# A change to a kernel

A Trainium2 kernel in raw Bass. Each change is traced through the code before it is run; then its result is given, and at the end why.

## The inputs

From the reference program:

~~~python
kernel_name = 'mk_adj_resnorm_d2_adj_r2_05a495'
~~~

The reference program's inputs, by name, type and shape:

~~~text
x: float32 [64, 128, 128]
adj: float32 [128, 128]
L0_gnn_Wg0: float32 [128, 128]
L0_gnn_bg0: float32 [128]
L0_gnn_Wg1: float32 [128, 128]
L0_gnn_bg1: float32 [128]
L0_gnn_Wih: float32 [4, 512, 128]
L0_gnn_Whh: float32 [4, 512, 128]
L0_gnn_bih: float32 [4, 512]
L0_gnn_bhh: float32 [4, 512]
L1_gnn_W1: float32 [256, 128]
L1_gnn_b1: float32 [256]
L1_gnn_g1: float32 [256]
L1_gnn_be1: float32 [256]
L1_gnn_W2: float32 [128, 256]
L1_gnn_b2: float32 [128]
L1_gnn_g2: float32 [128]
L1_gnn_be2: float32 [128]
~~~

## The kernel

This version passes the check below. Parts that the changes do not touch are left out, as marked.

~~~python
import concourse.bass as bass
from concourse import mybir
from concourse.alu_op_type import AluOpType as ALU
from contextlib import ExitStack
F32 = mybir.dt.float32
F32R = mybir.dt.float32r
ACT = mybir.ActivationFunctionType
AX = mybir.AxisListType
B, T, D = 64, 128, 128
HID = 256
HALVES = HID // D
GATES = 4
I, F, G, O = range(GATES)
SKIPS = 4
NB = 4
COLS = NB * T
SLOTS = 2
CHUNKS = B // NB
EPS = 1e-5
FUNCS = {I: ACT.Sigmoid, F: ACT.Sigmoid, G: ACT.Tanh, O: ACT.Sigmoid}
ROW_BIH, ROW_BHH = 0, SKIPS * GATES
ROW_BG0 = 2 * SKIPS * GATES
# ... lines 23 to 28 left out
NROWS = ROW_BE2 + 1
def lstm_plan(p):
    windows = T // p
    per_chunk = 8 if windows % 16 == 0 else 7
    return per_chunk, windows // (per_chunk * SLOTS)
def gates_of(step):
    return [I, G, O] if step == 0 else [I, G, F, O]
def need(engine, counter, value):
    if not (isinstance(value, int) and value <= 0):
        engine.wait_ge(counter, value)
def at_chunk(j, stage):
    c = j - stage
    return None if isinstance(c, int) and not 0 <= c < CHUNKS else c
def pipelined(engine, lag, unroll, iteration):
    first = -(-(lag + SLOTS) // unroll) * unroll
    for j in range(first):
        iteration(j, j % unroll)
    with engine.Fori(first, CHUNKS - unroll + 1, unroll) as j:
        for n in range(unroll):
            iteration(j + n, n)
    for j in range(CHUNKS, CHUNKS + lag):
        iteration(j, j % unroll)
def written_out(engine, lag, unroll, iteration):
    for j in range(CHUNKS + lag):
        iteration(j, j % unroll)
def build(nc, x, adj, Wg0, bg0, Wg1, bg1, Wih, Whh, bih, bhh, W1, b1, g1, be1, W2, b2, g2, be2, out):
# ... lines 55 to 57 left out
    with kept:
        def sb(name, shape, dt=F32, where=kept):
            return where.enter_context(nc.sbuf_tensor(name, shape, dt))
        def sem(name):
            return kept.enter_context(nc.semaphore(name))
# ... lines 63 to 70 left out
        bank = [kept.enter_context(nc.psum_tensor(f"bank{n}", [128, COLS], F32)) for n in range(8)]
        lstm_mem = ExitStack()
        w_hi = [[sb(f"w_hi{p}{k}", [128, GATES, D], F32R, lstm_mem) for k in range(1 if p == 0 else 2)] for p in range(SKIPS)]
        w_lo = [[sb(f"w_lo{p}{k}", [128, GATES, D], F32R, lstm_mem) for k in range(1 if p == 0 else 2)] for p in range(SKIPS)]
        gnn_mem = ExitStack()
        first_gnn(nc, sb, sem, gnn_mem, bank, x_v, adj, Wg0, bg0, Wg1, bg1, Wih, Whh, bih, bhh, W1, b1, g1, be1,
# ... lines 77 to 81 left out
def first_gnn(nc, sb, sem, mem, bank, x_v, adj, Wg0, bg0, Wg1, bg1, Wih, Whh, bih, bhh, W1, b1, g1, be1,
# ... lines 83 to 85 left out
    NG = len(P1_GATES)
    def tile(name, shape, dt=F32):
        return sb(name, shape, dt, mem)
# ... lines 89 to 104 left out
    GROUPS = [(0, 0)] + [(p, k) for p in range(1, SKIPS) for k in range(2)]
# ... lines 106 to 131 left out
    x_in = [sem(f"x_in{k}") for k in range(SLOTS)]
    agg_made, agg_out = sem("agg_made"), sem("agg_out")
    pre1_made, pre1_out = sem("pre1_made"), sem("pre1_out")
    h1_out = sem("h1_out")
# ... lines 136 to 140 left out
    P_ADJ, P_ROWS, P_W, P_HAT, P_LSTM = 1, 2, 3, 4, 5
    LATE = {CHUNKS + k: (1 + 2 * k, 2 + 2 * k) for k in range(len(GROUPS) // 2)}
    def group_bank(n):
        return agg_bank if n and n % 2 == 0 else spare
    def by_gate(ap):
        return ap.rearrange("p (g d) -> p g d", g=GATES)
    def load_lstm_weights(engine, n):
        p, k = GROUPS[n]
        engine.dma_start(w_nat[n][:, :, :], (Wih, Whh)[k][p].rearrange("(g h) d -> h g d", g=GATES)).then_inc(w_in[n], 16)
    VECTORS = ((ROW_BIH, bih.rearrange("p (g h) -> (p g) h", g=GATES), SKIPS * GATES),
# ... lines 151 to 154 left out
    VECTORS_BY_ACT = 4
    def load_vector(engine, n, counter):
        row, v, size = VECTORS[n]
        engine.dma_start(rows[row:row + size, :], v).then_inc(counter, 16)
    with nc.Block() as block:
        @block.sync
        def _(sp):
            def load_x(k):
                sp.dma_start(xs[k][:, :, :], x_v[:, k * NB:(k + 1) * NB, :]).then_inc(x_in[k], 16)
            sp.dma_start(adj_sb[:, :], adj).then_inc(adj_in, 16)
            load_x(0)
            sp.dma_start(bg1_row[:, :], bg1.rearrange("(o d) -> o d", o=1)).then_inc(wg_in, 16)
            sp.dma_start(wg0[:, :], Wg0).then_inc(wg_in, 16)
            sp.dma_start(wg1[:, :], Wg1).then_inc(wg_in, 16)
            load_x(1)
            load_lstm_weights(sp, 0)
            with sp.Fori(SLOTS, CHUNKS - SLOTS + 1, SLOTS) as c:
                for k in range(SLOTS):
                    sp.wait_ge(agg_made, c + (k - SLOTS + 1))
                    sp.dma_start(xs[k][:, :, :], x_v[:, bass.ds((c + k) * NB, NB), :]).then_inc(x_in[k], 16)
        @block.gpsimd
        def _(pool):
            nc.gpsimd.memset(ident[:, :], 0.0).then_inc(ident_zero, 1)
            nc.gpsimd.memset(ones[:, :], 1.0).then_inc(ones_made, 1)
            pool.wait_ge(ident_zero, 1)
            nc.gpsimd.affine_select(out=ident[:, :], in_=ident[:, :], compare_op=ALU.not_equal, fill=1.0, base=0,
                                    pattern=[[-1, 128]], channel_multiplier=1).then_inc(ident_made, 1)
            for n in range(VECTORS_BY_ACT, len(VECTORS)):
                load_vector(pool, n, rows_by_pool)
            pool.dma_start(w1_nat[:, :, :], W1.rearrange("(n h) d -> h n d", n=HALVES)).then_inc(small_in, 16)
            pool.dma_start(w2_nat[:, :, :], W2.rearrange("o (n h) -> o n h", n=HALVES)).then_inc(small_in, 16)
            for n in range(1, len(GROUPS)):
                load_lstm_weights(pool, n)
        @block.tensor
        def _(pe):
            def weight_group(n):
                pe.wait_ge(w_in[n], 16)
                need(pe, prep_lo, n - 1)
                for g in range(GATES):
                    last = nc.tensor.transpose(group_bank(n)[:, g * D:(g + 1) * D], w_nat[n][:, g, :], ident[:, :])
                last.then_inc(prep_made, 1)
# ... lines 196 to 224 left out
            def iteration(j, n):
                c, k = at_chunk(j, CELL), (n - CELL) % SLOTS
                if c is not None:
                    need(pe, gates_out, c * NG)
                    pe.wait_ge(h2_lo_out, c + 1)
                    for g in P1_GATES:
                        ps = gate_bank[g][:, :]
                        nc.tensor.matmul(ps, w_hi[0][0][:, g, :], h2_hi[k][:, :], start=True, stop=False)
                        nc.tensor.matmul(ps, w_hi[0][0][:, g, :], h2_lo[k][:, :], start=False, stop=False)
                        nc.tensor.matmul(ps, w_lo[0][0][:, g, :], h2_hi[k][:, :], start=False, stop=True).then_inc(gates_made, 1)
                c = at_chunk(j, H2)
                if c is not None:
                    pe.wait_ge(z2_out, c + 1)
                    need(pe, h2_lo_out, c)
                    for b in range(NB):
                        last = nc.tensor.matmul(h2_bank[:, b * T:(b + 1) * T], z2[:, b, :], adjT[:, :], start=True, stop=True)
# ... lines 241 to 252 left out
                if c is not None:
                    pe.wait_ge(x_in[n % SLOTS], (c - n % SLOTS) * (16 // SLOTS) + 16)
                    for b in range(NB):
                        last = nc.tensor.matmul(agg_bank[:, b * T:(b + 1) * T], xs[n % SLOTS][:, b, :], adjT[:, :], start=True, stop=True)
                    last.then_inc(agg_made, 1)
                if isinstance(j, int):
                    early(j)
# ... lines 260 to 263 left out
        def _(act):
            for n in range(VECTORS_BY_ACT):
                load_vector(act, n, rows_by_act)
            def weight_group(n):
                p, k = GROUPS[n]
                act.wait_ge(prep_made, P_LSTM + n)
                nc.scalar.copy(w_hi[p][k][:, :, :], by_gate(group_bank(n)[:, :])).then_inc(prep_hi, 1)
            def early(j):
                if j == 0:
                    act.wait_ge(dve_prep, 5)
                    nc.scalar.activation(degs[:, 6:7], degs[:, 4:5], ACT.Sqrt).then_inc(root_out, 1)
                if j == 1:
                    act.wait_ge(prep_made, P_W)
                    nc.scalar.copy(w1T[:, :, :], bank[2][:, 0:2 * D].rearrange("p (n d) -> p n d", n=HALVES))
                    nc.scalar.copy(w2T[:, :, :], bank[2][:, 2 * D:4 * D].rearrange("p (n d) -> p n d", n=HALVES)).then_inc(act_prep, 1)
                if j == 2:
                    weight_group(0)
            act.wait_ge(prep_made, P_ADJ)
            nc.scalar.copy(adjT[:, :], bank[0][:, 0:T]).then_inc(act_prep, 1)
            nc.scalar.copy(bg1_all[:, 0, :], bank[0][:, 128:256])
            nc.scalar.copy(a_normT[:, :], bank[0][:, 256:384]).then_inc(act_prep, 1)
            def iteration(j, n):
                lstm = at_chunk(j, CELL)
                if lstm is not None:
                    need(act, state_made, lstm)
                    for k, g in enumerate(P1_GATES):
                        act.wait_ge(gates_made, lstm * NG + (k + 1))
                        nc.scalar.activation(gate[g][:, :], gate_bank[g][:, :], FUNCS[g],
                                             bias=gate_bias[:, g:g + 1]).then_inc(gates_out, 1)
                c, k = at_chunk(j, H2), (n - H2) % SLOTS
                if c is not None:
                    act.wait_ge(h2_made, c + 1)
                    nc.scalar.activation(h2_hi[k][:, :], h2_bank[:, :], ACT.Relu).then_inc(h2_hi_out, 1)
                c = at_chunk(j, H1)
                if c is not None:
                    act.wait_ge(pre1_out, c + 1)
                    nc.scalar.activation(h1[:, :, :], pre1[:, :, :], ACT.Relu).then_inc(h1_out, 1)
                if lstm is not None:
                    act.wait_ge(cell_made, lstm + 1)
                    nc.scalar.activation(cell_tanh[:, :], cell[:, :], ACT.Tanh).then_inc(tanh_out, 1)
                c = at_chunk(j, AGG)
                if c is not None:
                    act.wait_ge(agg_made, c + 1)
                    nc.scalar.copy(agg[:, :], agg_bank[:, :]).then_inc(agg_out, 1)
                if isinstance(j, int):
                    early(j)
                    for n in LATE.get(j, ()):
                        weight_group(n)
            pipelined(act, CELL, SLOTS, iteration)
        @block.vector
        def _(dve):
            done = [0]
            def step(ins):
                done[0] += 1
                ins.then_inc(dve_prep, 1)
                dve.wait_ge(dve_prep, done[0])
            def weight_group(n):
                p, k = GROUPS[n]
                dve.wait_ge(prep_hi, n + 1)
                nc.vector.tensor_tensor(w_lo[p][k][:, :, :], by_gate(group_bank(n)[:, :]), w_hi[p][k][:, :, :].bitcast(F32),
                                        ALU.subtract).then_inc(prep_lo, 1)
            def early(j):
                if j == 0:
                    dve.wait_ge(root_out, 1)
                    step(nc.vector.reciprocal(degs[:, 5:6], degs[:, 6:7]))
                    step(nc.vector.tensor_scalar(a_half[:, :], a_norm[:, :], degs[:, 5:6], None, ALU.mult))
                    dve.wait_ge(prep_made, P_ROWS)
                    step(nc.vector.tensor_copy(cols[:, :], bank[1][:, 0:NROWS]))
                    nc.vector.tensor_tensor(gate_bias[:, :], cols[:, ROW_BIH:ROW_BHH], cols[:, ROW_BHH:ROW_BG0], ALU.add)
                    nc.vector.tensor_scalar(agg_bias[:, 0, :], bank[1][:, 128:256], cols[:, ROW_BG0:ROW_BG0 + 1], None,
                                            ALU.mult).then_inc(bias_made, 1)
# ... lines 335 to 341 left out
            dve.wait_ge(ident_made, 1)
            step(nc.vector.tensor_tensor(a_norm[:, :], adj_sb[:, :], ident[:, :], ALU.add))
            step(nc.vector.tensor_tensor(a_diag[:, :], a_norm[:, :], ident[:, :], ALU.mult))
            nc.vector.reduce_sum(degs[:, 0:1], a_norm[:, :], AX.X)
            nc.vector.reduce_sum(degs[:, 2:3], a_diag[:, :], AX.X)
            dve.wait_ge(act_prep, 2)
            step(nc.vector.reduce_sum(degs[:, 1:2], a_normT[:, :], AX.X))
            step(nc.vector.tensor_tensor(degs[:, 3:4], degs[:, 0:1], degs[:, 1:2], ALU.add))
            step(nc.vector.tensor_tensor(degs[:, 4:5], degs[:, 3:4], degs[:, 2:3], ALU.subtract))
            def iteration(j, n):
# ... lines 352 to 356 left out
                if c is not None:
                    dve.wait_ge(pre1_made, c + 1)
                    need(dve, h1_out, c)
                    nc.vector.tensor_tensor(pre1[:, :, :], h1_bank[:, :].rearrange("p (b t) -> p b t", b=NB),
                                            agg_bias[:, :, :].to_broadcast([128, NB, T]), ALU.add).then_inc(pre1_out, 1)
                c = at_chunk(j, Z2)
                if c is not None:
                    dve.wait_ge(z2_made, c + 1)
                    nc.vector.tensor_tensor(z2[:, :, :], z2_bank[:, :].rearrange("p (b t) -> p b t", b=NB),
                                            bg1_all[:, :, :].to_broadcast([128, NB, D]), ALU.add).then_inc(z2_out, 1)
                c, k = at_chunk(j, H2), (n - H2) % SLOTS
                if c is not None:
# ... lines 369 to 387 left out
def lstms(nc, sb, sem, mem, bank, H_hi, H_lo, gate_bias, w_hi, w_lo):
# ... lines 389 to 403 left out
    START = GATES
# ... lines 405 to 411 left out
    def positions(buf, i, p, per_chunk, x, step):
        first = i * (SLOTS * per_chunk) + x * per_chunk
        grouped = buf[:, 0:T // p * p, :].rearrange("d (w s) b -> d w s b", s=p)
        return grouped[:, bass.ds(first, per_chunk), step, :]
    def earlier(i, p):
        covered, read = (SLOTS * lstm_plan(q)[0] * q for q in (p - 1, p))
        return i * (read // covered) + -(-read // covered)
    with nc.Block() as block:
        @block.gpsimd
        def _(pool):
            for counters in (gates_made, gates_out, cell_made, tanh_out, state_out, forgot, split):
                for x in range(SLOTS):
                    pool.sem_inc(counters[x], START)
        @block.tensor
        def _(pe):
            for p, per_chunk, iters, at, per in plan:
                n = per_chunk * B
                with pe.Fori(0, iters) as i:
                    if p > 2:
                        _, _, _, at0, per0 = plan[p - 3]
                        for y in range(SLOTS):
                            pe.wait_ge(state_out[y], earlier(i, p) * per0["steps"] + at0["steps"])
                    gate_no = 0
                    for step in range(p):
                        gates = gates_of(step)
                        before = gates_of(step - 1 if step > 0 else p - 1)
                        for x in range(SLOTS):
                            in_hi = positions(H_hi, i, p, per_chunk, x, step)
                            in_lo = positions(H_lo, i, p, per_chunk, x, step)
                            for g in gates:
                                ps = bank[x * GATES + g][:, 0:n]
                                if g in before:
                                    pe.wait_ge(gates_out[x], i * per["gates"] + (
                                        at["gates"] + gate_no - len(before) + before.index(g) + 1))
                                nc.tensor.matmul(ps, w_hi[p - 1][0][:, g, :], in_hi, start=True, stop=False)
                                nc.tensor.matmul(ps, w_hi[p - 1][0][:, g, :], in_lo, start=False, stop=False)
                                last = nc.tensor.matmul(ps, w_lo[p - 1][0][:, g, :], in_hi, start=False, stop=step == 0)
                                if step == 0:
                                    last.then_inc(gates_made[x], 1)
                        if step > 0:
                            for x in range(SLOTS):
                                pe.wait_ge(state_out[x], i * per["steps"] + (at["steps"] + step))
                                for g in gates:
                                    ps = bank[x * GATES + g][:, 0:n]
                                    nc.tensor.matmul(ps, w_hi[p - 1][1][:, g, :], state_hi[x][:, 0:n], start=False, stop=False)
                                    nc.tensor.matmul(ps, w_hi[p - 1][1][:, g, :], state_lo[x][:, 0:n], start=False, stop=False)
                                    nc.tensor.matmul(ps, w_lo[p - 1][1][:, g, :], state_hi[x][:, 0:n],
                                                     start=False, stop=True).then_inc(gates_made[x], 1)
                        gate_no += len(gates)
        @block.scalar
        def _(act):
            for p, per_chunk, iters, at, per in plan:
                n = per_chunk * B
                def gate_functions(i, x, step, gate_no, which):
                    for k in which:
                        g, j = gates_of(step)[k], (p - 1) * GATES + gates_of(step)[k]
                        act.wait_ge(gates_made[x], i * per["gates"] + (at["gates"] + gate_no + k + 1))
                        nc.scalar.activation(act_sb[x][g][:, 0:n], bank[x * GATES + g][:, 0:n], FUNCS[g],
                                             bias=gate_bias[:, j:j + 1]).then_inc(gates_out[x], 1)
                def tanh_of_cell(i, x, step):
                    act.wait_ge(cell_made[x], i * per["steps"] + (at["steps"] + step + 1))
                    nc.scalar.activation(cell_tanh[x][:, 0:n], cell[x][:, 0:n], ACT.Tanh).then_inc(tanh_out[x], 1)
                with act.Fori(0, iters) as i:
                    gate_no = 0
                    for step in range(p):
                        count = len(gates_of(step))
                        for x in range(SLOTS):
                            if step == 0:
                                act.wait_ge(split[x], i * (2 * per["steps"]) + (2 * (at["steps"] - START) + START - 1))
                            gate_functions(i, x, step, gate_no, range(2))
                            if x > 0:
                                tanh_of_cell(i, x - 1, step)
                            gate_functions(i, x, step, gate_no, range(2, count))
                        tanh_of_cell(i, SLOTS - 1, step)
                        gate_no += count
        @block.vector
        def _(dve):
            base_forgot = START
            for p, per_chunk, iters, at, per in plan:
                n = per_chunk * B
                per_forgot = 2 * (p - 1)
                def cell_input(i, x, step, gate_no):
                    gate = act_sb[x]
                    dve.wait_ge(gates_out[x], i * per["gates"] + (at["gates"] + gate_no + 2))
                    target, counter = (cell[x], cell_made[x]) if step == 0 else (cell_in[x], forgot[x])
                    nc.vector.tensor_tensor(target[:, 0:n], gate[I][:, 0:n], gate[G][:, 0:n], ALU.mult).then_inc(counter, 1)
                def cell_update(i, x, step, gate_no):
                    gate = act_sb[x]
                    dve.wait_ge(gates_out[x], i * per["gates"] + (at["gates"] + gate_no + 3))
                    nc.vector.tensor_tensor(cell[x][:, 0:n], gate[F][:, 0:n], cell[x][:, 0:n], ALU.mult).then_inc(forgot[x], 1)
                    dve.wait_ge(forgot[x], i * per_forgot + (base_forgot + 2 * step))
                    nc.vector.tensor_tensor(cell[x][:, 0:n], cell[x][:, 0:n], cell_in[x][:, 0:n], ALU.add).then_inc(cell_made[x], 1)
                def new_state(i, x, step, gate_no):
                    dve.wait_ge(gates_out[x], i * per["gates"] + (at["gates"] + gate_no + len(gates_of(step))))
                    dve.wait_ge(tanh_out[x], i * per["steps"] + (at["steps"] + step + 1))
                    nc.vector.tensor_tensor(state[x][:, 0:n], act_sb[x][O][:, 0:n], cell_tanh[x][:, 0:n],
                                            ALU.mult).then_inc(split[x], 1)
                def split_state(i, x, step):
                    if step == p - 1:
                        to_hi = positions(H_hi, i, p, per_chunk, x, step)
                        to_lo = positions(H_lo, i, p, per_chunk, x, step)
                        st = state[x][:, 0:n].rearrange("p (w b) -> p w b", b=B)
                    else:
                        to_hi, to_lo, st = state_hi[x][:, 0:n], state_lo[x][:, 0:n], state[x][:, 0:n]
                    done = i * (2 * per["steps"]) + 2 * (at["steps"] - START + step) + START
                    dve.wait_ge(split[x], done + 1)
                    nc.vector.tensor_copy(to_hi, st).then_inc(split[x], 1)
                    dve.wait_ge(split[x], done + 2)
                    nc.vector.tensor_tensor(to_lo, st, to_hi.bitcast(F32), ALU.subtract).then_inc(state_out[x], 1)
                with dve.Fori(0, iters) as i:
                    gate_no = 0
                    for step in range(p):
                        for x in range(SLOTS):
                            cell_input(i, x, step, gate_no)
                            if x > 0:
                                new_state(i, x - 1, step, gate_no)
                            if step > 0:
                                cell_update(i, x, step, gate_no)
                            if x > 0:
                                split_state(i, x - 1, step)
                        new_state(i, SLOTS - 1, step, gate_no)
                        split_state(i, SLOTS - 1, step)
                        gate_no += len(gates_of(step))
                base_forgot += iters * per_forgot
def second_gnn(nc, sb, sem, mem, bank, x_v, out_v, H_hi, H_lo, ident, a_hatT, w1T, w2T, cols):
    x1 = sb("x1", [128, B, D])
    hid = [sb(f"hid{n}", [128, B * T]) for n in range(HALVES)]
    o_all = hid[0]
    RING = 4
    xr = [sb(f"xr{k}", [128, NB, D]) for k in range(SLOTS)]
    h_sum = [sb(f"h_sum{k}", [128, NB, T]) for k in range(SLOTS)]
    res = [sb(f"res{k}", [128, NB, D]) for k in range(SLOTS)]
    normed = [sb(f"normed{k}", [128, NB, D]) for k in range(RING)]
    hh = [sb(f"hh{k}", [128, HALVES, COLS]) for k in range(SLOTS)]
    agg = [hh[k][:, 0, :] for k in range(SLOTS)]
    x1_plus = h_sum
    st = [sb(f"st{k}", [128, NB, 6]) for k in range(RING)]
    mean_var = [sb(f"mean_var{k}", [128, NB, 2]) for k in range(RING)]
    neg_mean, root, rstd, shift_row = (
        [sb(f"{n}{k}", [128, NB, 1]) for k in range(RING)] for n in ("neg_mean", "root", "rstd", "shift_row"))
    mean = [mean_var[k][:, :, 0:1] for k in range(RING)]
    eps = sb("eps", [128, 1])
    warm = sb("warm", [128, 1])
    ones = sb("ones2", [128, 128])
    diag_scale, diag_shift = sb("diag_scale", [128, D]), sb("diag_shift", [128, D])
    shift_all = sb("shift_all", [128, 1, D])
    bst = [sb(f"bst{n}", [128, CHUNKS, 6]) for n in range(3)]
    bmv = sb("bmv", [128, 3, 2])
    broot, brs, scale, mshift, shift = (sb(n, [128, 3, 1]) for n in ("broot", "brs", "scale", "mshift", "shift"))
    xr_in = [sem(f"xr_in{k}") for k in range(SLOTS)]
    stored = [sem(f"stored{k}") for k in range(RING)]
    ones_made = sem("ones2_made")
    centred = sem("centred")
    eps_made, bn_root, bn_step, bn1_done, bn2_done = (sem(n) for n in ("eps_made", "bn_root", "bn_step", "bn1_done", "bn2_done"))
    hsum_out, hT_made, res_out = (sem(n) for n in ("hsum_out", "hT_made", "res_out"))
    x1_kept = [sem(f"x1_kept{k}") for k in range(SLOTS)]
    st_out, var_out, root_out, rstd_out, neg_out, shift_out, part_a, part_b = (
        sem(n) for n in ("st_out", "var_out", "ln_root_out", "rstd_out", "neg_out", "shift_out", "part_a", "part_b"))
    agg_made, agg_out, hid_made, hid_out, bst_out = (sem(n) for n in ("agg2_made", "agg2_out", "hid_made", "hid_out", "bst_out"))
    hh_out, o_made, o_out, ost_out = (sem(n) for n in ("hh_out", "o_made", "o_out", "ost_out"))
    diags_made, shift_all_made, shift_all_out, plus_out, mix_made = (
        sem(n) for n in ("diags_made", "shift_all_made", "shift_all_out", "plus_out", "mix_made"))
    TURN, LN, LN_END, AGG, HIDDEN, STATS = 0, 1, 2, 3, 5, 7
    MIX, START, END_DVE, END_ACT = range(4)
    def ln_stats(dve, c, past, k, rows):
        for b in range(NB):
            last = nc.vector.bn_stats(st[k][:, b, :], rows(b))
        last.then_inc(st_out, 1)
    def ln_aggr(dve, c, past, k):
        dve.wait_ge(st_out, c + (past + 1))
        for b in range(NB):
            last = nc.vector.bn_aggr(mean_var[k][:, b, :], st[k][:, b, :])
        last.then_inc(var_out, 1)
    def ln_root(act, c, past, k):
        act.wait_ge(var_out, c + (past + 1))
        nc.scalar.activation(root[k][:, :, 0], mean_var[k][:, :, 1], ACT.Sqrt, bias=eps[:, 0:1]).then_inc(root_out, 1)
    def ln_rstd(dve, c, past, k):
        dve.wait_ge(root_out, c + (past + 1))
        nc.vector.reciprocal(rstd[k][:, :, 0], root[k][:, :, 0]).then_inc(rstd_out, 1)
    def ln_shift(pool, c, past, k):
        pool.wait_ge(var_out, c + (past + 1))
        nc.gpsimd.tensor_scalar(neg_mean[k][:, :, 0], mean_var[k][:, :, 0], -1.0, None, ALU.mult).then_inc(neg_out, 1)
        pool.wait_ge(neg_out, c + (past + 1))
        pool.wait_ge(rstd_out, c + (past + 1))
        nc.gpsimd.tensor_tensor(shift_row[k][:, :, 0], neg_mean[k][:, :, 0], rstd[k][:, :, 0], ALU.mult).then_inc(shift_out, 1)
    def ln_by_act(act, c, past, k, rows, target, batches):
        act.wait_ge(shift_out, c + (past + 1))
        for b in batches:
            last = nc.scalar.activation(target[:, b, :], rows(b), ACT.Identity, bias=shift_row[k][:, b, :],
                                        scale=rstd[k][:, b, :])
        last.then_inc(part_a, 1)
    def ln_by_dve(k, rows, target, batches):
        for b in batches:
            last = nc.vector.tensor_scalar(target[:, b, :], rows(b), mean[k][:, b, 0:1], rstd[k][:, b, 0:1],
                                           ALU.subtract, ALU.mult)
        last.then_inc(part_b, 1)
    def res_rows(k):
        return lambda b: res[k][:, b, :]
    def mix_bank(ring):
        return bank[RING + ring]
    def mix_rows(ring):
        return lambda b: mix_bank(ring)[:, b * D:(b + 1) * D]
    ACT1, POOL1 = range(0, 3), range(3, NB)
    ACT3, DVE3 = range(0, 3), range(3, NB)
    def batch_norm(dve, count, which, gain, bias, done):
        lo, hi = which[0], which[-1] + 1
        for n in which:
            last = nc.vector.bn_aggr(bmv[:, n, :], bst[n][:, :, :].rearrange("p c s -> p (c s)"))
        last.then_inc(bn_step, 1)
        dve.wait_ge(bn_root, count // 4 + 1)
        nc.vector.reciprocal(brs[:, lo:hi, 0], broot[:, lo:hi, 0]).then_inc(bn_step, 1)
        dve.wait_ge(bn_step, count + 2)
        nc.vector.tensor_tensor(scale[:, lo:hi, 0], brs[:, lo:hi, 0], gain, ALU.mult).then_inc(bn_step, 1)
        dve.wait_ge(bn_step, count + 3)
        nc.vector.tensor_tensor(mshift[:, lo:hi, 0], bmv[:, lo:hi, 0], scale[:, lo:hi, 0], ALU.mult).then_inc(bn_step, 1)
        dve.wait_ge(bn_step, count + 4)
        nc.vector.tensor_tensor(shift[:, lo:hi, 0], bias, mshift[:, lo:hi, 0], ALU.subtract).then_inc(done, 1)
    def columns(c):
        return bass.ds(c * COLS, COLS)
    def batches_of(c):
        return bass.ds(c * NB, NB)
    with nc.Block() as block:
        @block.sync
        def _(sp):
            def keep(c, k):
                sp.wait_ge(part_a, c + 1)
                sp.wait_ge(part_b, c + 1)
                sp.dma_start(x1[:, batches_of(c), :], normed[k][:, :, :]).then_inc(x1_kept[k], 16)
            for k in range(SLOTS):
                sp.dma_start(xr[k][:, :, :], x_v[:, k * NB:(k + 1) * NB, :]).then_inc(xr_in[k], 16)
            with sp.Fori(SLOTS, CHUNKS - SLOTS + 1, SLOTS) as c:
                for k in range(SLOTS):
                    sp.wait_ge(res_out, c + (k - SLOTS + 1))
                    sp.dma_start(xr[k][:, :, :], x_v[:, batches_of(c + k), :]).then_inc(xr_in[k], 16)
                    keep(c + (k - SLOTS), k)
            for c in range(CHUNKS - SLOTS, CHUNKS):
                keep(c, c % SLOTS)
            with sp.Fori(0, CHUNKS - RING + 1, RING) as c:
                for k in range(RING):
                    sp.wait_ge(part_a, c + (CHUNKS + k + 1))
                    sp.wait_ge(part_b, c + (CHUNKS + k + 1))
                    sp.dma_start(out_v[:, batches_of(c + k), :], normed[k][:, :, :]).then_inc(stored[k], 16)
            for k in range(RING):
                sp.wait_ge(stored[k], 16 * (CHUNKS // RING) + 16)
        @block.gpsimd
        def _(pool):
            for k in range(RING):
                pool.sem_inc(stored[k], 16)
            nc.gpsimd.memset(eps[:, :], EPS).then_inc(eps_made, 1)
            nc.gpsimd.memset(ones[:, :], 1.0).then_inc(ones_made, 1)
            def first_pass(j, n):
                c, k = at_chunk(j, TURN), n % SLOTS
                if c is not None:
                    need(pool, hT_made, c + (1 - SLOTS))
                    nc.gpsimd.tensor_tensor(h_sum[k][:, :, :].rearrange("p b t -> p t b"), H_hi[:, :, batches_of(c)].bitcast(F32),
                                            H_lo[:, :, batches_of(c)].bitcast(F32), ALU.add).then_inc(hsum_out, 1)
                c, k = at_chunk(j, LN_END), (n - LN_END) % SLOTS
                if c is not None:
                    ln_shift(pool, c, 0, k)
                    mine = slice(POOL1.start, POOL1.stop)
                    shape = [128, len(POOL1), D]
                    nc.gpsimd.tensor_tensor(normed[k][:, mine, :], res[k][:, mine, :], mean[k][:, mine, :].to_broadcast(shape),
                                            ALU.subtract).then_inc(centred, 1)
                    pool.wait_ge(centred, c + 1)
                    nc.gpsimd.tensor_tensor(normed[k][:, mine, :], normed[k][:, mine, :], rstd[k][:, mine, :].to_broadcast(shape),
                                            ALU.mult).then_inc(part_b, 1)
            def plus_shift(c, n):
                k = n % SLOTS
                need(pool, mix_made, c + (1 - SLOTS))
                nc.gpsimd.tensor_tensor(x1_plus[k][:, :, :], x1[:, batches_of(c), :],
                                        shift_all[:, :, :].to_broadcast([128, NB, D]), ALU.add).then_inc(plus_out, 1)
            written_out(pool, LN_END, SLOTS, first_pass)
            pool.wait_ge(hT_made, CHUNKS)
            for k in range(SLOTS):
                pool.wait_ge(x1_kept[k], 16 * (CHUNKS // SLOTS))
            pool.wait_ge(shift_all_out, 1)
            def third_pass(j, n):
                c = at_chunk(j, MIX)
                if c is not None:
                    plus_shift(c, n)
                c, k = at_chunk(j, END_DVE), (n - END_DVE) % RING
                if c is not None:
                    ln_shift(pool, c, CHUNKS, k)
            written_out(pool, END_DVE, RING, third_pass)
        @block.tensor
        def _(pe):
            def first_pass(j, n):
                c, k = at_chunk(j, HIDDEN), (n - HIDDEN) % SLOTS
                if c is not None:
                    pe.wait_ge(agg_out, c + 1)
                    need(pe, hid_out, c + (1 - SLOTS))
                    for h in range(HALVES):
                        last = nc.tensor.matmul(bank[4 + 2 * k + h][:, :], w1T[:, h, :], agg[k], start=True, stop=True)
                    last.then_inc(hid_made, 1)
                c, k = at_chunk(j, TURN), (n - TURN) % SLOTS
                if c is not None:
                    pe.wait_ge(hsum_out, c + 1)
                    need(pe, res_out, c + (1 - SLOTS))
                    for b in range(NB):
                        last = nc.tensor.transpose(bank[k][:, b * D:(b + 1) * D], h_sum[k][:, b, :], ident[:, :])
                    last.then_inc(hT_made, 1)
                c, k = at_chunk(j, AGG), (n - AGG) % SLOTS
                if c is not None:
                    pe.wait_ge(part_a, c + 1)
                    pe.wait_ge(part_b, c + 1)
                    need(pe, agg_out, c + (1 - SLOTS))
                    for b in range(NB):
                        last = nc.tensor.matmul(bank[2 + k][:, b * T:(b + 1) * T], normed[k][:, b, :], a_hatT[:, :], start=True, stop=True)
                    last.then_inc(agg_made, 1)
            def second_pass(c, n):
                k = n % SLOTS
                need(pe, o_out, c + (1 - SLOTS))
                for h in range(HALVES):
                    pe.wait_ge(hh_out, c * HALVES + (h + 1))
                    last = nc.tensor.matmul(bank[k][:, :], w2T[:, h, :], hh[k][:, h, :], start=h == 0, stop=h == HALVES - 1)
                last.then_inc(o_made, 1)
            def third_pass(c):
                ring, k = c % RING, c % SLOTS
                need(pe, part_a, c + (CHUNKS + 1 - RING))
                need(pe, part_b, c + (CHUNKS + 1 - RING))
                for b in range(NB):
                    nc.tensor.matmul(mix_rows(ring)(b), o_all[:, c * COLS + b * T:c * COLS + (b + 1) * T], diag_scale[:, :], start=b == 0, stop=False)
                pe.wait_ge(plus_out, c + 1)
                nc.tensor.matmul(mix_bank(ring)[:, :], ident[:, :], x1_plus[k][:, :, :].rearrange("p b d -> p (b d)"),
                                 start=False, stop=True).then_inc(mix_made, 1)
            written_out(pe, HIDDEN, SLOTS, first_pass)
            written_out(pe, 0, SLOTS, second_pass)
            pe.wait_ge(ones_made, 1)
            pe.wait_ge(diags_made, 1)
            nc.tensor.matmul(bank[2][:, 0:D], ones[:, :], diag_shift[:, :], start=True, stop=True).then_inc(shift_all_made, 1)
            for c in range(CHUNKS):
                third_pass(c)
        @block.scalar
        def _(act):
            act.wait_ge(eps_made, 1)
            nc.scalar.activation(warm[:, :], eps[:, :], ACT.Sqrt)
            def first_pass(j, n):
                c, k = at_chunk(j, HIDDEN), (n - HIDDEN) % SLOTS
                if c is not None:
                    act.wait_ge(hid_made, c + 1)
                    for h in range(HALVES):
                        last = nc.scalar.activation(hid[h][:, columns(c)], bank[4 + 2 * k + h][:, :],
                                                    ACT.Identity, bias=cols[:, ROW_B1 + h:ROW_B1 + h + 1])
                    last.then_inc(hid_out, 1)
                c, k = at_chunk(j, LN_END), (n - LN_END) % SLOTS
                if c is not None:
                    ln_by_act(act, c, 0, k, res_rows(k), normed[k], ACT1)
                c, k = at_chunk(j, AGG), (n - AGG) % SLOTS
                if c is not None:
                    act.wait_ge(agg_made, c + 1)
                    nc.scalar.copy(agg[k], bank[2 + k][:, :]).then_inc(agg_out, 1)
                c, k = at_chunk(j, LN), (n - LN) % SLOTS
                if c is not None:
                    ln_root(act, c, 0, k)
            def second_pass(c, n):
                k = n % SLOTS
                need(act, o_made, c + (1 - SLOTS))
                for h in range(HALVES):
                    nc.scalar.activation(hh[k][:, h, :], hid[h][:, columns(c)],
                                         ACT.Relu, bias=shift[:, h, :], scale=scale[:, h, :]).then_inc(hh_out, 1)
            def third_pass(j, n):
                c, ring = at_chunk(j, END_ACT), (n - END_ACT) % RING
                if c is not None:
                    act.wait_ge(part_b, c + (CHUNKS + 1))
                    ln_by_act(act, c, CHUNKS, ring, mix_rows(ring), normed[ring], ACT3)
                c, ring = at_chunk(j, START), (n - START) % RING
                if c is not None:
                    ln_root(act, c, CHUNKS, ring)
            written_out(act, HIDDEN, SLOTS, first_pass)
            act.wait_ge(bn_step, 1)
            nc.scalar.activation(broot[:, 0:2, 0], bmv[:, 0:2, 1], ACT.Sqrt, bias=eps[:, 0:1]).then_inc(bn_root, 1)
            act.wait_ge(bn1_done, 1)
            written_out(act, 0, SLOTS, second_pass)
            act.wait_ge(bn_step, 5)
            nc.scalar.activation(broot[:, 2:3, 0], bmv[:, 2:3, 1], ACT.Sqrt, bias=eps[:, 0:1]).then_inc(bn_root, 1)
            act.wait_ge(shift_all_made, 1)
            nc.scalar.copy(shift_all[:, 0, :], bank[2][:, 0:D]).then_inc(shift_all_out, 1)
            written_out(act, END_ACT, RING, third_pass)
        @block.vector
        def _(dve):
            def first_pass(j, n):
                start, k = at_chunk(j, LN), (n - LN) % SLOTS
                end, e = at_chunk(j, LN_END), (n - LN_END) % SLOTS
                stats = at_chunk(j, STATS)
                def hidden_stats(h):
                    if stats is not None:
                        ins = nc.vector.bn_stats(bst[h][:, bass.ds(stats, 1), :].rearrange("p c s -> p (c s)"), hid[h][:, columns(stats)])
                        if h == HALVES - 1:
                            ins.then_inc(bst_out, 1)
                if stats is not None:
                    dve.wait_ge(hid_out, stats + 1)
                hidden_stats(0)
                if end is not None:
                    need(dve, x1_kept[e], (end - e) * (16 // SLOTS))
                    need(dve, agg_made, end + (1 - SLOTS))
                    ln_rstd(dve, end, 0, e)
                if start is not None:
                    dve.wait_ge(hT_made, start + 1)
                    dve.wait_ge(xr_in[k], (start - k) * (16 // SLOTS) + 16)
                    need(dve, part_a, start + (1 - SLOTS))
                    need(dve, part_b, start + (1 - SLOTS))
                    nc.vector.tensor_tensor(res[k][:, :, :], bank[k][:, :].rearrange("p (b d) -> p b d", b=NB),
                                            xr[k][:, :, :], ALU.add).then_inc(res_out, 1)
                if start is not None:
                    dve.wait_ge(res_out, start + 1)
                    ln_stats(dve, start, 0, k, res_rows(k))
                hidden_stats(1)
                if start is not None:
                    ln_aggr(dve, start, 0, k)
            def second_pass(c, n):
                k = n % SLOTS
                dve.wait_ge(o_made, c + 1)
                nc.vector.tensor_scalar(o_all[:, columns(c)], bank[k][:, :], cols[:, ROW_B2:ROW_B2 + 1], None, ALU.add).then_inc(o_out, 1)
                dve.wait_ge(o_out, c + 1)
                nc.vector.bn_stats(bst[2][:, bass.ds(c, 1), :].rearrange("p c s -> p (c s)"), o_all[:, columns(c)]).then_inc(ost_out, 1)
            def third_pass(j, n):
                start, k = at_chunk(j, START), (n - START) % RING
                end, e = at_chunk(j, END_DVE), (n - END_DVE) % RING
                if start is not None:
                    dve.wait_ge(mix_made, start + 1)
                    ln_stats(dve, start, CHUNKS, k, mix_rows(k))
                if end is not None:
                    ln_rstd(dve, end, CHUNKS, e)
                if start is not None:
                    ln_aggr(dve, start, CHUNKS, k)
                if end is not None:
                    dve.wait_ge(stored[e], (end - e) * (16 // RING) + 16)
                    dve.wait_ge(rstd_out, end + (CHUNKS + 1))
                    ln_by_dve(e, mix_rows(e), normed[e], DVE3)
            written_out(dve, STATS, SLOTS, first_pass)
            dve.wait_ge(bst_out, CHUNKS)
            batch_norm(dve, 0, [0, 1], cols[:, ROW_G1:ROW_G1 + 2], cols[:, ROW_BE1:ROW_BE1 + 2], bn1_done)
            written_out(dve, 0, SLOTS, second_pass)
            dve.wait_ge(ost_out, CHUNKS)
            batch_norm(dve, 4, [2], cols[:, ROW_G2:ROW_G2 + 1], cols[:, ROW_BE2:ROW_BE2 + 1], bn2_done)
            dve.wait_ge(bn2_done, 1)
            nc.vector.tensor_scalar(diag_scale[:, :], ident[:, :], scale[:, 2, :], None, ALU.mult)
            nc.vector.tensor_scalar(diag_shift[:, :], ident[:, :], shift[:, 2, :], None, ALU.mult).then_inc(diags_made, 1)
            for k in range(SLOTS):
                dve.wait_ge(x1_kept[k], 16 * (CHUNKS // SLOTS))
            written_out(dve, END_DVE, RING, third_pass)
_INS = ["x", "adj", "L0_gnn_Wg0", "L0_gnn_bg0", "L0_gnn_Wg1", "L0_gnn_bg1", "L0_gnn_Wih", "L0_gnn_Whh", "L0_gnn_bih",
        "L0_gnn_bhh", "L1_gnn_W1", "L1_gnn_b1", "L1_gnn_g1", "L1_gnn_be1", "L1_gnn_W2", "L1_gnn_b2", "L1_gnn_g2",
        "L1_gnn_be2"]
def kernel(**inputs):
    import numpy as _np
    import concourse.bacc as _bacc
    from concourse import mybir as _mybir
    from concourse.bass_utils import run_bass_kernel_spmd as _run
    nc = _bacc.Bacc("TRN2", target_bir_lowering=False, num_devices=1)
    arrays, args = {}, []
    for name in _INS:
        a = _np.ascontiguousarray(inputs[name])
        arrays[f"in_{name}_dram"] = a
        args.append(nc.dram_tensor(f"in_{name}_dram", a.shape, _mybir.dt.from_np(a.dtype), kind="ExternalInput").ap())
    args.append(nc.dram_tensor("out_dram", (B, T, D), _mybir.dt.float32, kind="ExternalOutput").ap())
    build(nc, *args)
    r = _run(nc, [arrays], core_ids=[0])
    return r.results[0]["out_dram"]
~~~

## The check

Each version is built for the chip and then run in the instruction-level simulator with its race detector on. The run must end, and the outputs must be finite and agree with the reference within bounds. A version can fail by a data race, a semaphore race, a deadlock, NaN or inf, wrong values, a read of memory that it has not written, or a refusal by the build. The simulator fills memory that was never written with NaN and refuses most reads of bytes that still belong to an earlier tile.

## Change 1, to the kernel above

~~~diff
--- before.py
+++ after.py
@@ -551,6 +551,8 @@
         [sb(f"{n}{k}", [128, NB, 1]) for k in range(RING)] for n in ("neg_mean", "root", "rstd", "shift_row"))
     mean = [mean_var[k][:, :, 0:1] for k in range(RING)]
     eps = sb("eps", [128, 1])
+    halves = sb("halves", [128, NB])
+    bn_hack = sem("bn_hack")
     warm = sb("warm", [128, 1])
     ones = sb("ones2", [128, 128])
     diag_scale, diag_shift = sb("diag_scale", [128, D]), sb("diag_shift", [128, D])
@@ -587,10 +589,13 @@
         nc.scalar.activation(root[k][:, :, 0], mean_var[k][:, :, 1], ACT.Sqrt, bias=eps[:, 0:1]).then_inc(root_out, 1)
     def ln_rstd(dve, c, past, k):
         dve.wait_ge(root_out, c + (past + 1))
-        nc.vector.reciprocal(rstd[k][:, :, 0], root[k][:, :, 0]).then_inc(rstd_out, 1)
+        nc.vector.reciprocal(root[k][:, :, 0], root[k][:, :, 0]).then_inc(neg_out, 0) if False else None
     def ln_shift(pool, c, past, k):
         pool.wait_ge(var_out, c + (past + 1))
+        nc.gpsimd.tensor_scalar(root[k][:, :, 0], mean_var[k][:, :, 1], EPS, None, ALU.add).then_inc(bn_hack, 1)
         nc.gpsimd.tensor_scalar(neg_mean[k][:, :, 0], mean_var[k][:, :, 0], -1.0, None, ALU.mult).then_inc(neg_out, 1)
+        pool.wait_ge(bn_hack, c + (past + 1))
+        nc.gpsimd.tensor_tensor(rstd[k][:, :, 0], root[k][:, :, 0], halves[:, :], ALU.pow).then_inc(rstd_out, 1)
         pool.wait_ge(neg_out, c + (past + 1))
         pool.wait_ge(rstd_out, c + (past + 1))
         nc.gpsimd.tensor_tensor(shift_row[k][:, :, 0], neg_mean[k][:, :, 0], rstd[k][:, :, 0], ALU.mult).then_inc(shift_out, 1)
@@ -657,6 +662,7 @@
         def _(pool):
             for k in range(RING):
                 pool.sem_inc(stored[k], 16)
+            nc.gpsimd.memset(halves[:, :], -0.5)
             nc.gpsimd.memset(eps[:, :], EPS).then_inc(eps_made, 1)
             nc.gpsimd.memset(ones[:, :], 1.0).then_inc(ones_made, 1)
             def first_pass(j, n):
@@ -762,7 +768,7 @@
                     nc.scalar.copy(agg[k], bank[2 + k][:, :]).then_inc(agg_out, 1)
                 c, k = at_chunk(j, LN), (n - LN) % SLOTS
                 if c is not None:
-                    ln_root(act, c, 0, k)
+                    pass
             def second_pass(c, n):
                 k = n % SLOTS
                 need(act, o_made, c + (1 - SLOTS))
@@ -776,7 +782,7 @@
                     ln_by_act(act, c, CHUNKS, ring, mix_rows(ring), normed[ring], ACT3)
                 c, ring = at_chunk(j, START), (n - START) % RING
                 if c is not None:
-                    ln_root(act, c, CHUNKS, ring)
+                    pass
             written_out(act, HIDDEN, SLOTS, first_pass)
             act.wait_ge(bn_step, 1)
             nc.scalar.activation(broot[:, 0:2, 0], bmv[:, 0:2, 1], ACT.Sqrt, bias=eps[:, 0:1]).then_inc(bn_root, 1)
@@ -804,7 +810,7 @@
                 if end is not None:
                     need(dve, x1_kept[e], (end - e) * (16 // SLOTS))
                     need(dve, agg_made, end + (1 - SLOTS))
-                    ln_rstd(dve, end, 0, e)
+                    pass
                 if start is not None:
                     dve.wait_ge(hT_made, start + 1)
                     dve.wait_ge(xr_in[k], (start - k) * (16 // SLOTS) + 16)
@@ -831,7 +837,7 @@
                     dve.wait_ge(mix_made, start + 1)
                     ln_stats(dve, start, CHUNKS, k, mix_rows(k))
                 if end is not None:
-                    ln_rstd(dve, end, CHUNKS, e)
+                    pass
                 if start is not None:
                     ln_aggr(dve, start, CHUNKS, k)
                 if end is not None:
~~~

### Trace

1. The diff by hunk.
   - Setup: adds `halves` [128, 4] F32 (16 bytes per partition) and semaphore `bn_hack`.
   - `ln_rstd`: the body becomes `... if False else None`, so only its wait would remain if it were called.
   - `ln_shift` (Pool): writes `root[k]` = variance + EPS (`bn_hack`), then `rstd[k]` = `root[k]` pow `halves` (`rstd_out`).
   - Pool start: memset of `halves` to -0.5, with no increment.
   - ACT first and third pass: the `ln_root` calls go.
   - DVE first and third pass: the `ln_rstd` calls go; the `need` lines above the first stay.

2. Is `halves` written before its first read? The memset is the first Pool compute instruction. The read follows `pool.wait_ge(var_out, c + (past + 1))`. For c=0 that wait rests on `bn_aggr`, on `res_out`, on `hT_made`, on `hsum_out`, which is incremented by a later Pool instruction. Each Q7 core runs its own share in order, and core k holds the same 16 partitions in both instructions; the Trainium skill's GPSIMD page warns only about partitions written by a different core. The `hsum_out` chain closes this, and shapes [128, 4] agree.

3. Are the new operands legal? `root`, `mean_var`, `rstd` and `halves` are all in SBUF, so the rule that GpSimd has no PSUM access is met. Whether Pool takes `ALU.pow` in `tensor_tensor` the Trainium skill does not say; this remains a small open risk of refusal. With -0.5 as exponent the value is 1/sqrt(var + EPS), the same as before.

4. Do the counts agree? `bn_hack` rises once per `ln_shift`. In the first pass c=0 waits for 1, c=15 for 16; in the third pass c=0 waits for 17, c=15 for 32. `rstd_out` has the same sequence, now solely from Pool. `root_out` loses both its producers and its only waits, since `ln_rstd` is never called. No wait lacks its increments, so no deadlock appears here.

5. Are `root[k]` and `rstd[k]` overwritten too early? In the first pass, slot k is reused after two chunks. `var_out` for chunk c follows DVE's `need(dve, part_a, start + (1 - SLOTS))` and the same for `part_b`, that is, at least c-1. Chunk c-2's normalisation by ACT and Pool has then finished reading `rstd[k]`. In the third pass, `mix_made` follows PE's `need(pe, part_a, c + (CHUNKS + 1 - RING))` and its `part_b` twin, so chunk c-4 is finished. These lines close it.

6. Is `mean_var[k]` safe? Its readers are now Pool twice in `ln_shift`, Pool in the subtract, and DVE in the third pass. The same `part_a`/`part_b` waits precede the next `bn_aggr` into the slot. Closed.

7. What did the removed DVE `ln_rstd` order besides its own result? The lines before it are
   `need(dve, x1_kept[e], (end - e) * (16 // SLOTS))` and `need(dve, agg_made, end + (1 - SLOTS))`.
   Formerly `rstd_out` was incremented after them on DVE. Pool's wait on `rstd_out`, and ACT's wait on `shift_out` after it, thus inherited two facts: the DMA from `normed[e]` into `x1` two chunks ago had landed, and PE's aggregation had read `normed[e]`. Now Pool increments `rstd_out` itself. The question is whether another path carries these facts to Pool.

8. Take c=2, slot 0, whose previous content is chunk 0. Pool handles it at j=4 (LN_END=2). Before its write to `normed[0][:, 3:4, :]` it waits for `hT_made` >= 3 (the TURN for chunk 4), `var_out` >= 3, and its own `bn_hack`, `neg_out`, `rstd_out`.
   - `var_out` = 3 comes from DVE iteration j=3, with start=2 and end=1. There `need(dve, x1_kept[1], 0)` and `need(dve, agg_made, 0)` emit nothing. DVE does wait `part_a` >= 1 and `part_b` >= 1, which says only that chunk 0's `normed[0]` was written.
   - The waits for end=2, `x1_kept[0]` >= 16 and `agg_made` >= 1, come on DVE at j=4, after `var_out` reached 3. Nothing Pool awaits for chunk 2 depends on them.
   - `hT_made` = 3 comes from PE's TURN at j=2. PE's AGG of chunk 0 stands at j=3, after TURN of chunk 3. So `hT_made` >= 3 says nothing of that read.

9. Who reads `normed[0]` for chunk 0 meanwhile? SP's `sp.dma_start(x1[:, batches_of(c), :], normed[k][:, :, :]).then_inc(x1_kept[k], 16)` reads the whole slot, and PE's `nc.tensor.matmul(bank[2 + k]..., normed[k][:, b, :], ...)` reads it as stationary operand. Pool's `normed[k][:, mine, :]` subtract for chunk 2 covers b=3, overlapping both. Neither `x1_kept[0]` nor `agg_made` is awaited by Pool there. A DMA signals completion by its semaphore, as the Trainium skill's DMA page states, and in this pass these engines are ordered only by semaphores. This pair is unordered.

10. ACT's write to `normed[0][:, 0:3, :]` for chunk 2, at j=4: at j=3 ACT ran `act.wait_ge(agg_made, c + 1)` for chunk 0, so the PE read is ordered before it. The DMA read is not: `shift_out` now carries no `x1_kept`. That is a second unordered pair.

11. A middle chunk, c=8: Pool needs `var_out` >= 9, from DVE j=9, whose end=7 waits `agg_made` >= 6 and `x1_kept[1]` for chunk 5. Chunk 6, the one in slot 0, is not covered. The last, c=15: DVE j=16 with end=14 covers chunk 12, not 13. The gap persists in every reuse.

12. Third pass: DVE still waits `stored[e]` before `ln_by_dve`, and ACT waits `part_b` before its write, so `normed` is guarded against the output DMA. DVE also waits `rstd_out`, now from Pool, before reading `rstd`. Pool's wait for full `x1_kept` comes before that pass. Closed there.

13. Weighing: the missing order on `normed[k]` exists on every schedule from chunk 2 on, and a race detector needs no unlucky timing. The refusal over `pow` is only possible. Counts and `halves` hold. The forecast is a data race between Pool's (and ACT's) writes to `normed[0]` and chunk 0's DMA and matmul reads.

Verdict before the run: it fails with a data race (chance of passing: 7 in 100).

### Result

The version failed with a data race.

~~~text
RaceCondition: Single-core race (core 0)
WRITE(normed0) without proper synchronization with prior op READ(normed0) which is PE instruction #1340, but this WRITE is only synchronized with PE instructions through #1332.
Prior Instruction I-2967 :  PE Matmult out=[dt.float32@bank2_set+384:[[512, 128], [1, 128]]] in=[dt.float32@a_hatT_set:[[128, 128], [1, 128]], dt.float32@normed0_set+384:[[512, 128], [1, 128]]] start_tensor_calc=True stop_tensor_calc=True tile_size=(128, 128) tile_position=(0, 0)  update:S[agg2_made]++1
Current Instruction I-2608 :  PL TensorTensor out=[dt.float32@normed0_set+384:[[512, 128], [1, 128]]] in=[dt.float32@res0_set+384:[[512, 128], [1, 128]], dt.float32@mean_var0_set+6:[[8, 128], [2, 1], [0, 128]]] op=AluOpType.subtract  update:S[centred]++1
~~~

## Trying a fix

Step 8 found it: PE #1340 is chunk 0's b=3 aggregation read of `normed0`; #1332, eight instructions earlier, ends chunk 2's TURN. I-2608 is Pool's chunk 2 subtract. Waiting for `agg_made` and `x1_kept[k]` before `ln_shift` guards Pool and, through `shift_out`, ACT (step 10).

~~~diff
--- before.py
+++ after.py
@@ -674,4 +674,6 @@
                 c, k = at_chunk(j, LN_END), (n - LN_END) % SLOTS
                 if c is not None:
+                    need(pool, x1_kept[k], (c - k) * (16 // SLOTS))
+                    need(pool, agg_made, c + (1 - SLOTS))
                     ln_shift(pool, c, 0, k)
                     mine = slice(POOL1.start, POOL1.stop)
~~~

For chunk 2 the waits are 16 on `x1_kept[0]` and 1 on `agg_made`: chunk 0's DMA and matmuls. Later chunks follow the same counts. Both producers need only chunk c-2's normalisation and earlier turns, so no cycle arises, and no space is added. Other slots stay ordered through `part_a` and `part_b`. The remaining risk is a later fault or a numerical difference from `ALU.pow`, hidden so far by the early stop. Chance of passing: 88 in 100.

The patched version passed the check.

The run confirms the predicted order and that `ALU.pow` is accepted; it was not repeated on a chip. The patch cures the fault. It gives up overlap: Pool's `pow` now waits as well, though waits before the subtract, plus an `x1_kept` wait on ACT, would do. DVE's two `need` lines stay. Neither new line was tested alone. The forecast's "need only" is false: in PE's order chunk c-2's AGG also follows TURN c+1 and HIDDEN c-4. There is still no cycle: Pool makes `h_sum` for chunk c+1 one iteration before its new waits for chunk c.

## Why change 1 failed

The rule is in the code and the Trainium skill's overview: engines synchronize only through semaphores, so an engine may rewrite a buffer only when waits or explicit drains, the writer's own or inherited ones, put its readers on other engines and in DMAs first. Before the change, DVE's `need(dve, x1_kept[e], ...)` and `need(dve, agg_made, ...)` stood before its `rstd_out` increment, and Pool and ACT inherited them. The change moved that increment to Pool and left the two waits on DVE, so neither Pool nor ACT inherits them in time. On a chip Pool may change an operand before PE reads it, so harm is possible, depending on timing.

The trace in hindsight. The forecast was right. Steps 7 and 8 decided it, by asking what the moved `rstd_out` increment had carried; step 9 names the very pair of the message. The lines that steps 5 and 6 cite are too narrow for the start of the third pass. For its chunk 0 PE waits `part_a` >= 13, while slot 0 was last used by first-pass chunk 14, which makes 15. The full `x1_kept` waits on Pool and DVE before that pass close it.

The DMA read of `normed[0]` into `x1`, against the Pool and ACT writes of steps 9 and 10, follows from the code but the message does not name it. The patched version orders it: Pool's `x1_kept` wait precedes `shift_out`, which ACT awaits.

The doubt over `ALU.pow` in step 3 is settled for the build and simulator, since the patched version keeps that line.

To carry over. When a semaphore's increment moves to another engine, list the waits that stood before it on the old engine, and check for each reuse of a shared buffer that the consumers still get the order they need from them, by their own waits or by another path.
